# A change to a kernel

A Trainium2 kernel in raw Bass. Each change is traced through the code before it is run; then its result is given, and at the end why.

## The inputs

From the reference program:

~~~python
kernel_name = 'mk_xattn_ffn_d2_seqx_r8_54e696'
~~~

The reference program's inputs, by name, type and shape:

~~~text
x: float32 [32, 128, 128]
ctx_1024: float32 [32, 128, 128]
L0_xattn_w_q: float32 [128, 128]
L0_xattn_b_q: float32 [128]
L0_xattn_w_k: float32 [128, 128]
L0_xattn_b_k: float32 [128]
L0_xattn_w_v: float32 [128, 128]
L0_xattn_b_v: float32 [128]
L0_xattn_w_o: float32 [128, 128]
L0_xattn_b_o: float32 [128]
L0_ffn_gate_w: float32 [8, 128]
L0_ffn_expert_w: float32 [8, 128, 128]
L1_xattn_Wq: float32 [128, 128]
L1_xattn_bq: float32 [128]
L1_xattn_Wk: float32 [128, 128]
L1_xattn_bk: float32 [128]
L1_xattn_Wv: float32 [128, 128]
L1_xattn_bv: float32 [128]
L1_xattn_Wo: float32 [128, 128]
L1_xattn_bo: float32 [128]
L1_ffn_router_w: float32 [128, 8]
L1_ffn_gate_proj: float32 [8, 128, 352]
L1_ffn_up_proj: float32 [8, 128, 352]
L1_ffn_down_proj: float32 [8, 352, 128]
~~~

## The kernel

This version passes the check below. Parts that the changes do not touch are left out, as marked.

~~~python
import math
from contextlib import ExitStack
import concourse.bass as bass
from concourse import mybir
ALU = mybir.AluOpType
ACT = mybir.ActivationFunctionType
AX_X = mybir.AxisListType.X
F32 = mybir.dt.float32
BF16 = mybir.dt.bfloat16
FP16 = mybir.dt.float16
I32 = mybir.dt.int32
B = 32
T = 128
D = 128
H = 16
DH = D // H
G = 4
NG = B // G
GT = G * T
VW = DH + 1
WIDE_BUFS = 3
H2 = H // 2
# ... lines 23 to 28 stand in the diff
QK_IN = 16 * 2 * 2 * 2 * len(RUNS)
STORED = 16
C4 = 4
NC = H // C4
E = 8
F = 352
FCH = ((0, 128), (128, 128), (256, 96))
SLOTS = 2 * B + E
ROW = D + 2
LIST = B * T + T
SPARE = 2 * B * T
PAD = LIST // T // 3
NEG = -1e30
EPS = 1e-5
def earlier(count):
    return max(count, 0) if isinstance(count, int) else count
# ... lines 45 to 58 left out
def all_groups(eng, body, count=NG):
    for n in range(count):
        body(Group(n // 2, n % 2))
def middle_groups(eng, body, count=NG):
    for n in range(1, count - 1):
        body(Group(n // 2, n % 2))
def seq(n):
    return 0 <= n < B
# ... lines 67 to 91 left out
BMAX = 4
ROWS = 3
# ... lines 94 to 98 left out
FIRST, LAST = Group(0, 0), Group(NG // 2 - 1, 1)
# ... lines 100 to 115 left out
def build(nc, a, out):
    ctx = ExitStack()
    in_use = []
    def sem(name):
        in_use.append(nc.alloc_semaphore(name=name))
        return in_use[-1]
# ... lines 122 to 127 left out
    with ctx:
        def sb(name, shape, dt=F32, to=ctx):
            return to.enter_context(nc.sbuf_tensor(name, shape, dt))
        banks = ctx.enter_context(nc.psum_tensor("bank", [128, 8 * 512], F32))
        bank = [banks[:, i * 512:(i + 1) * 512] for i in range(8)]
# ... lines 133 to 142 left out
        all_tokens = sb("all_tokens", [128, 128], BF16)
# ... lines 144 to 160 left out
        filled = nc.alloc_semaphore(name="filled")
        expert1_w = sb("expert1_w", [128, E * (2 * F + len(FCH) * D)])
        gate_up_w = expert1_w[:, 0:E * 2 * F].rearrange("p (e k f) -> p e k f", e=E, k=2)
        down_w = expert1_w[:, E * 2 * F:].rearrange("p (e c d) -> p e c d", e=E, c=len(FCH))
# ... lines 165 to 176 stand in the diff
        values = [sb(f"values{l}", [128, B, D], to=attn) for l in range(2)]
        wide_values = [sb(f"wide_values{p}", [128, H2, 3, VW], to=attn) for p in range(WIDE_BUFS)]
        early_in = [[nc.alloc_semaphore(name=f"early_in{l}{g}") for g in range(QK_BUFS)] for l in range(2)]
        def load_side(eng, l, g, side, signal):
            tile, src, runs = (qq, q_parts[g], RUNS) if side == "q" else (kk, k_parts[l][g], K_RUNS)
            for slot, part, count in runs:
                by_half = src[part:part + count].rearrange("c d (a i) t -> a (c d) i t", a=2)
                for s in range(2):
                    row = s * HALF + slot * DH
                    for u in range(2):
                        heads = slice(u * C4, (u + 1) * C4)
# ... lines 188 to 193 stand in the diff
                load_side(eng, l, g, side, early_in[l][g])
        def row_stats(dve, g, src, ln):
# ... lines 196 to 219 left out
        class Norm:
            def __init__(self, name, own):
# ... lines 222 to 225 left out
                self.stats_s, self.mv_s, self.veps_s, self.rstd_s, self.shift_s, self.xn_s = (
                    sem(f"{name}_{k}") for k in ("stats", "mv", "veps", "rstd", "shift", "xn"))
        def rows(x, g):
            return x[bass.ds(g.n * G, G)].rearrange("b t d -> t b d")
# ... lines 230 to 236 stand in the diff
            kq_ps, v_ps = sem("pj_kq_ps"), sem("pj_v_ps")
            part0, rest0, part1, part2, v_sum = (sem(f"pj_{k}") for k in ("part0", "rest0", "part1", "part2", "v_sum"))
            with ExitStack() as own, nc.Block() as block:
                two = lambda k, shape, dt=F32: [sb(f"pj_{k}{p}", shape, dt, own) for p in range(2)]
                ln = Norm("pj_ln", own)
                c_g = [sb(f"pj_c{k}", [128, G, D], to=own) for k in range(C_BUFS)]
                c_t, x_t = two("ct", [128, GT]), two("xt", [128, GT])
                parts = {i: [sb(f"pj_parts{p}{i}", [128, 3, GT], BF16, own) for p in range(2)] for i in (0, KEYS)}
                rest = [sb(f"pj_rest{i}", [128, GT], to=own) for i in range(3)]
                ct_bank, xt_bank, kq_bank, v_bank, w_bank = bank[0], bank[1], bank[2:5], bank[5:7], bank[7]
                w_raw = [sb(f"w_raw{i}", [128, D], to=own) for i in range(5)]
# ... lines 248 to 254 stand in the diff
                by_column = lambda name: a[name].partition_broadcast(128)
                FIRST_IN, REST_IN = 16 * 10, 16 * 15
# ... lines 257 to 262 left out
                def kept_before(eng, g, i):
                    if i in out_of:
                        eng.wait_ge(stored[out_of[i][0]][g.p], earlier(g.turn * STORED))
                @block.sync
                def _(sp):
# ... lines 268 to 275 left out
                    def store(g):
                        for i in (0, KEYS):
                            side, to = out_of[i]
# ... lines 279 to 292 left out
                    for k in range(2):
                        from_rows = a["L1_xattn_Wo"][k * HALF:(k + 1) * HALF].rearrange("(u r) n -> u (r n)", u=2)
                        for j in range(C4):
                            row = k * HALF + j * 2 * DH
                            later_on(wo[1][row:row + 2 * DH, :], from_rows[:, j * DH * D:(j + 1) * DH * D])
                    later_on(bq[1][:], by_row("L1_xattn_bq"))
                    later_on(bo[1][:], by_column("L1_xattn_bo"))
                    for n in range(NG):
# ... lines 301 to 306 stand in the diff
                def _(pe):
                    def turn_context(g):
                        pe.wait_ge(c_in[g.n % C_BUFS], g.n // C_BUFS * 16 + 16)
                        pe.wait_ge(c_kept, earlier(g.n))
                        for t in range(G):
                            mm = pe.transpose(ct_bank[:, t * T:(t + 1) * T], c_g[g.n % C_BUFS][:, t, :], ident[:])
                        mm.then_inc(c_turned, 1)
                    def turn_rows(g):
                        pe.wait_ge(ln.xn_s, g.n + 1)
                        pe.wait_ge(x_kept, earlier(g.n))
                        for t in range(G):
                            mm = pe.transpose(xt_bank[:, t * T:(t + 1) * T], ln.xn[g.p][:, t, :], ident[:])
                        mm.then_inc(x_turned, 1)
                    def turn_weights(*some):
                        for i, (w, n) in enumerate(some):
                            mm = pe.transpose(w_bank[:, i * D:i * D + n], w, ident[0:n, 0:n])
                        mm.then_inc(w_turned, 1)
                    def products(g):
# ... lines 325 to 332 left out
                        for l in range(2):
                            pe.wait_ge(v_sum, earlier((g.n - 1) * 2 + l + 1))
                            for t in range(G):
                                mm = pe.matmul(v_bank[l][:, t * D:(t + 1) * D], c_t[g.p][:, t * T:(t + 1) * T], wv[l][:],
                                               start=True, stop=True)
                            mm.then_inc(v_ps, 1)
                    pe.wait_ge(made, 1)
# ... lines 340 to 404 left out
                def _(dve):
# ... lines 406 to 419 left out
                    def keep_values(g):
                        for l in range(2):
                            dve.wait_ge(v_ps, g.n * 2 + l + 1)
                            dve.tensor_tensor(
                                values[l][:, g.n * G:(g.n + 1) * G, :], v_bank[l][:].rearrange("t (b d) -> t b d", b=G),
                                bv[l][:].unsqueeze(1).broadcast_to([128, G, D]), ALU.add).then_inc(v_sum, 1)
# ... lines 426 to 433 left out
                    for n in range(NG):
# ... lines 435 to 461 left out
                            dve.tensor_copy(gate0_w[:], w_bank[:, D:D + E])
# ... lines 463 to 470 stand in the diff
                        pool.wait_ge(part1, g.n * 3 + i + 1)
# ... lines 472 to 474 left out
                    pool.memset(ident[:], 0.0).then_inc(zeroed, 1)
                    pool.memset(minus_half[:], -0.5).then_inc(zeroed, 1)
                    pool.memset(epsilon[:], EPS).then_inc(zeroed, 1)
                    pool.memset(minus_one[:], -1.0).then_inc(zeroed, 1)
                    pool.wait_ge(zeroed, 4)
                    pool.affine_select(out=ident[:], in_=ident[:], compare_op=ALU.not_equal, fill=1.0, base=0,
                                       pattern=[[-1, 128]], channel_multiplier=1).then_inc(made, 1)
                    row_rstd(pool, FIRST, ln)
                    row_rstd(pool, FIRST.after(), ln)
# ... lines 484 to 492 stand in the diff
                    pool.memset(e_base[:], math.e)
# ... lines 494 to 506 stand in the diff
                                       pattern=[[1, 128]], channel_multiplier=-1)
                    pool.affine_select(out=later[:], in_=later[:], compare_op=ALU.is_ge, fill=NEG, base=0,
                                       pattern=[[-1, 128]], channel_multiplier=1)
                    pool.affine_select(out=earlier_tokens[:], in_=earlier_tokens[:], compare_op=ALU.is_gt, fill=0.0,
                                       base=0, pattern=[[1, 128]], channel_multiplier=-1)
                    for n in range(NG):
# ... lines 513 to 520 left out
        def attention_tiles(own):
            neg_max = [sb(f"nm{p}", [128, H], to=own) for p in range(2)]
            max_parts = [sb(f"mp{p}", [128, 2, HALF], BF16, own) for p in range(2)]
            max_t = [sb(f"mt{p}", [128, T], BF16, own) for p in range(3)]
            probs_pair = [sb(f"pr{u}", [128, 2 * C4 * T], to=own) for u in range(NC // 2)]
            probs = [probs_pair[c // 2][:, c % 2 * C4 * T:(c % 2 + 1) * C4 * T] for c in range(NC)]
            o_t = [sb(f"ot{p}", [128, 2 * T], to=own) for p in range(2)]
            rec = [sb(f"rc{p}", [128, H], to=own) for p in range(2)]
            o_n = [sb(f"on{p}", [128, D], to=own) for p in range(2)]
            o_nt = [sb(f"ont{p}", [128, T], to=own) for p in range(2)]
            return neg_max, max_parts, max_t, probs_pair, probs, o_t, rec, o_n, o_nt, sem("cleared")
        def attention(l, own, tiles, follower=None, ahead_of_it=None):
# ... lines 533 to 539 stand in the diff
            y_ps, y_s, zero_s, biased = s("y_ps"), s("y"), s("zero"), s("biased")
            wide_s = s("wide")
            PAIRS = NC // 2
            ST = 2 if causal else 3
            END = B + 3
# ... lines 545 to 551 stand in the diff
                turned, kept, sc_ps, small, laid_s = s("turned"), s("kept"), s("sc_ps"), s("small"), s("laid")
                both_s, count_ps, diff_s, share_s, weighed_s = s("both"), s("count_ps"), s("diff"), s("share"), s("weighed")
# ... lines 554 to 556 left out
                new = lambda name, shape, dt=F32: sb(f"rr{name}", shape, dt, own)
                both = {c: new(f"both{c}", [128, c + 1, E], BF16) for c in sorted({b.count for b in BATCHES})}
                free, base = new("free", [128, E]), new("base", [128, E])
                top1, expert_own = ahead_of_it(own)
                row = [new(f"row{p}", [128, 2, BMAX, ROW]) for p in range(ROWS)]
# ... lines 562 to 566 left out
                high, best, diff, den = [new(f"high{k}", [128, BMAX]) for k in range(2)], *(
# ... lines 568 to 573 left out
            def columns(n):
                return (n // G) % QK_BUFS, slice(n % G * T, (n % G + 1) * T)
            def score_banks(n, u):
                return lead_banks if n < AHEAD and u == 1 else s_banks
            def half(a, rows):
                return slice(a * HALF, a * HALF + rows)
# ... lines 580 to 603 stand in the diff
                        for k in range(2):
                            of = slice(k * HALF, (k + 1) * HALF)
                            sp.dma_start(future_h[to, k, :], future[of, :]).then_inc(halved, 16)
# ... lines 607 to 613 stand in the diff
                        for a in range(2):
                            to = pair[a].rearrange("p (j c) -> p j c", c=T)
                            pe.matmul(to[:, :, half(turn, HALF)], of[half(a, HALF), turn, :], ident4h[half(a, HALF), :, :],
                                      start=turn == 0, stop=False, skip_group_check=True)
# ... lines 618 to 627 stand in the diff
                        hide([s_pair[:, a * 512:(a + 1) * 512] for a in range(2)], future_h)
                    for j in range(C4):
                        for a in range(2):
                            mm = pe.matmul(s_pair[:, (a * C4 + j) * T:(a * C4 + j + 1) * T],
                                           qq[buf][half(a, PROD), u * C4 + j, t], kk[buf][half(a, PROD), u * C4 + j, t],
                                           start=not causal, stop=True, skip_group_check=causal)
                    mm.then_inc(s_ps, 1)
# ... lines 635 to 646 stand in the diff
                    pe.wait_ge(exp_s, earlier(k + 2 - ST))
                    to = [st_bank[(k + a) % ST] for a in range(2)]
                    hidden = causal and u == 1
                    if hidden:
# ... lines 651 to 661 stand in the diff
                        pe.wait_ge(zero_s, 1)
                    if c == 0:
# ... lines 664 to 669 left out
                    for j in range(C4):
                        mm = pe.matmul(o_bank[32 * j:32 * j + 2 * VW, c % 2 * T:(c % 2 + 1) * T],
                                       wide_values[n % WIDE_BUFS][:, c % 2 * C4 + j, c // 2:c // 2 + 2, :].rearrange("k s w -> k (s w)"),
                                       probs[c][:, j * T:(j + 1) * T], start=c == 0, stop=c // 2 == 1, skip_group_check=True)
                    mm.then_inc(pv_s, 1)
# ... lines 675 to 686 stand in the diff
                    pe.wait_ge(on_s, n + 1)
                    pe.matmul(m_bank[:, 0:D], o_nt[n % 2][:], wo[l][:], start=True, stop=True).then_inc(y_ps, 1)
                def turn_rows(bt, h):
                    pe.wait_ge(xn_s, bt.start + min(bt.count, G * h + G))
                    if bt.i == 0 and h == 0:
                        pe.wait_ge(top1.rest0, NG)
                    pe.wait_ge(placed_s, bt.i)
                    pe.wait_ge(kept, bt.halves_before + h)
                    for t in range(G):
                        mm = pe.transpose(r_bank[:, t * T:(t + 1) * T], row[bt.p][:, 0, G * h + t, 0:D], ident[:])
                    mm.then_inc(turned, 1)
                def score_rows(bt):
                    pe.wait_ge(kept, bt.halves_before + bt.halves)
                    for b in range(bt.count):
                        mm = pe.matmul(r_bank[:, b * E:(b + 1) * E], xn_t[:, b * T:(b + 1) * T], router_w[:],
                                       start=True, stop=True)
                    mm.then_inc(sc_ps, 1)
                def count_tokens(bt):
# ... lines 705 to 708 left out
                    for b in range(bt.count):
                        mm = pe.matmul(r_bank[:, (b + 1) * E:(bt.count + 1) * E].rearrange("t (b e) -> t b e", e=E),
                                       all_tokens[:], of[:, b:b + 1, :].broadcast_to([128, bt.count - b, E]),
                                       start=False, stop=True, skip_group_check=True)
                    mm.then_inc(count_ps, 1)
# ... lines 714 to 716 left out
                for n in range(-AHEAD, END):
# ... lines 718 to 721 left out
                    if causal and n == TURN_BACK:
                        top1.turn_back(pe, LAST)
                    if causal and n == TURN_QUERIES:
                        top1.turn_queries(pe, LAST)
                    if causal and n == QUERIES:
# ... lines 727 to 732 stand in the diff
                        if n == bt.counts():
                            count_tokens(bt)
# ... lines 735 to 737 left out
                    if seq(n - 1):
                        mix(n - 1, 2)
                        mix(n - 1, 3)
                    if seq(n - 2):
                        project_out(n - 2)
                    if seq(n + AHEAD):
                        scores(n + AHEAD, 1)
                    if seq(n):
# ... lines 746 to 753 stand in the diff
                    if not causal and n == HEAD_SCORE:
                        follower.score(pe, FIRST)
# ... lines 756 to 758 left out
                    if seq(n):
# ... lines 760 to 769 left out
            def on_scalar(act):
                def exponential(n, c):
                    act.wait_ge(st_ps, n * PAIRS + c // 2 + 1)
                    act.wait_ge(pv_s, earlier((n - 1) * NC + c + 1))
                    act.activation(probs[c], st_bank[(n * NC + c) % ST][:], ACT.Exp, scale=scale).then_inc(exp_s, 1)
# ... lines 775 to 778 left out
                def keep_normalised(n):
                    act.wait_ge(on_ps, n + 1)
                    act.wait_ge(y_ps, earlier(n - 1))
# ... lines 782 to 788 stand in the diff
                    act.wait_ge(sc_ps, bt.i)
                    act.copy(xn_t[:, h * GT:(h + 1) * GT], r_bank[:]).then_inc(kept, 1)
                def lay_rows(bt, h):
                    some = slice(G * h, G * h + G)
                    act.wait_ge(xn_s, bt.start + G * h + G)
                    act.copy(row[bt.p][:, 1, some, 0:D], row[bt.p][:, 0, some, 0:D]).then_inc(laid_s, 1)
# ... lines 795 to 798 left out
                def high(n):
                    high_half, _, of = halves_of_maxima(n)
                    act.wait_ge(max_s, (n + 1) * PAIRS)
                    act.wait_ge(mt_ps, earlier(n - 1))
                    act.copy(high_half, of).then_inc(hi_s, 1)
                def apply(bt, b):
# ... lines 805 to 808 left out
                    act.activation(row[bt.p][:, 0, b, 0:D], x_res[:, n, :], ACT.Identity, scale=rstd[:, n:n + 1],
                                   bias=shift[:, n:n + 1]).then_inc(xn_s, 1)
# ... lines 811 to 820 stand in the diff
                        if n == bt.counts():
# ... lines 822 to 825 left out
                    if seq(n):
# ... lines 827 to 837 left out
                    if causal and n == REST:
                        top1.query_second(act, LAST)
                    if seq(n - 1):
                        keep_output(n - 1)
                    for bt in BATCHES if causal else ():
                        for b in range(bt.count):
                            if n == bt.applies(b) and b % G < 2:
# ... lines 845 to 853 stand in the diff
                            if n == bt.applies(b) and b % G >= 2:
# ... lines 855 to 868 left out
            def clear_vector(dve):
# ... lines 870 to 872 left out
                dve.tensor_scalar(base[:], tile_no[:, 0:E], float(LIST), None, ALU.mult).then_inc(no_s, 1)
# ... lines 874 to 876 left out
            def on_vector(dve):
# ... lines 878 to 882 left out
                def reduce_pair(n, u):
                    dve.wait_ge(s_ps, n * PAIRS + u + 1)
# ... lines 885 to 889 left out
                def normalise(n):
# ... lines 891 to 897 left out
                    dve.tensor_tensor(o_n[n % 2][:].rearrange("q (h u d) -> q h u d", u=2, d=DH), view[:, :, :, 0:DH],
                                      dens.broadcast_to([128, H2, 2, DH]), ALU.mult).then_inc(norm_s, 1)
                def add(n):
                    dve.wait_ge(y_ps, n + 1)
                    dve.tensor_tensor(x_res[:, n, :], m_bank[:, 0:D], x_res[:, n, :], ALU.add).then_inc(y_s, 1)
                def low(n):
                    high_half, low_half, of = halves_of_maxima(n)
                    dve.wait_ge(hi_s, n + 1)
                    dve.tensor_tensor(low_half, of, high_half, ALU.subtract).then_inc(split_s, 1)
                def stats(n):
                    dve.wait_ge(y_s, n + 1)
# ... lines 909 to 923 left out
                def choose(bt, part):
# ... lines 925 to 937 left out
                    if part == 2:
                        step(dve.tensor_tensor(ranked[:, some], left[:, some], wide(high[1]), ALU.is_ge))
                        dve.wait_ge(share_s, bt.i)
                        dve.tensor_tensor(diff[:, some], high[1][:, some], high[0][:, some], ALU.subtract).then_inc(diff_s, 1)
# ... lines 942 to 946 left out
                def locate(bt, part):
# ... lines 948 to 955 left out
                    if part == 1:
# ... lines 957 to 962 left out
                        dve.tensor_tensor(row[bt.p][:, 1, some, D:D + 1], den[:, some].unsqueeze(2),
                                          row[bt.p][:, 0, some, D:D + 1], ALU.mult).then_inc(weighed_s, 1)
# ... lines 965 to 1037 left out
                if causal:
                    dve.wait_ge(no_s, len(both) + 1)
# ... lines 1040 to 1045 stand in the diff
                        follower.stats(dve, FIRST)
                    if not causal and n == HEAD_ROUTE:
                        follower.route(dve, FIRST)
                    if causal and n == TURN_BACK:
                        top1.add(dve, LAST)
# ... lines 1051 to 1058 stand in the diff
                        dve.wait_ge(biased, (n - 2) // G + 1)
                    if seq(n - 2):
# ... lines 1061 to 1070 left out
                    if n == -1:
                        dve.wait_ge(max_s, AHEAD * PAIRS)
# ... lines 1073 to 1098 left out
            def on_gpsimd(pool):
                def mask(n):
                    pool.wait_ge(exp_s, n * NC + 2)
                    pool.affine_select(out=probs_pair[0][:], in_=probs_pair[0][:], compare_op=ALU.is_ge, fill=0.0, base=0,
                                       pattern=[[0, 2 * C4], [1, T]], channel_multiplier=-1).then_inc(masked_s, 1)
                def bias(g):
                    x = x_res[:, g * G:(g + 1) * G, :]
                    pool.tensor_tensor(x, x, bo[0][:].unsqueeze(1).broadcast_to([128, G, D]), ALU.add).then_inc(biased, 1)
# ... lines 1107 to 1111 left out
                def split(n):
                    high_half, low_half, of = halves_of_maxima(n)
                    pool.wait_ge(max_s, (n + 1) * PAIRS)
                    pool.wait_ge(mt_ps, earlier(n - 1))
                    pool.tensor_copy(high_half, of).then_inc(hi_s, 1)
                    pool.wait_ge(hi_s, n + 1)
                    pool.tensor_tensor(low_half, of, high_half, ALU.subtract).then_inc(split_s, 1)
# ... lines 1119 to 1124 left out
                def tag(bt):
                    pool.wait_ge(moved[bt.p], bt.sent_before)
                    pool.iota(row[bt.p][:, :, 0:bt.count, D + 1:ROW].bitcast(I32), pattern=[[1, 2], [2, bt.count], [1, 1]],
                              base=bt.start * 2, channel_multiplier=2 * B).then_inc(tagged, 1)
                def move(bt, b, k):
# ... lines 1130 to 1135 left out
                    pool.indirect_dma_start(
                        sorted_in[:], bass.IndirectOffsetOnAxis(ap=place_i[bt.p][:, k, b:b + 1], axis=0),
                        row[bt.p][:, k, b, :], None).then_inc(moved[bt.p], 16)
# ... lines 1139 to 1146 left out
                for n in range(-AHEAD, END):
# ... lines 1148 to 1159 stand in the diff
                        row_rstd(pool, FIRST, follower.ln)
                    moves(n, 0)
                    if causal and n == POWER:
                        row_rstd(pool, LAST, top1.q_ln)
# ... lines 1164 to 1195 left out
        def experts0(own, cross):
            s = lambda name: sem(f"e0_{name}")
            q_out = [s(f"q_out{p}") for p in range(2)]
# ... lines 1199 to 1201 left out
            hot_ps, chosen_s, y_ps, y_s, z_ps, z_s = s("hot_ps"), s("chosen"), s("y_ps"), s("y"), s("z_ps"), s("z")
# ... lines 1203 to 1221 left out
            def turn_back(pe, g):
                if g.n == 0:
                    pe.wait_ge(cross.y_s, B)
                pe.wait_ge(y_s, g.n + 1)
                pe.wait_ge(z_s, earlier(g.n))
                for t in range(G):
                    mm = pe.transpose(z_bank(g)[:, t * T:(t + 1) * T], y_t[:, t * T:(t + 1) * T], ident[:])
                mm.then_inc(z_ps, 1)
            def turn_queries(pe, g):
                if g.n == 0:
                    pe.wait_ge(cross.norm_s, B)
                pe.wait_ge(q_ln.xn_s, g.n + 1)
                pe.wait_ge(q_kept, earlier(g.n))
                for t in range(G):
                    mm = pe.transpose(qt_bank(g)[:, t * T:(t + 1) * T], q_ln.xn[g.p][:, t, :], ident[:])
                mm.then_inc(q_turned, 1)
            def queries(pe, g):
                if g.n == 0:
                    pe.wait_ge(cross.ot_s, B)
# ... lines 1241 to 1246 left out
            def query_parts(act, g):
                act.wait_ge(q_ps, g.n + 1)
                act.wait_ge(q_out[g.p], earlier(g.turn * STORED))
# ... lines 1250 to 1276 left out
            def store_queries(sp, g):
                sp.wait_ge(part2, g.n + 1)
                store_parts(sp, q_parts[g.n], parts[g.p][:], q_out[g.p])
            def turn(pe, g):
                if g.n == 0:
                    pe.wait_ge(cross.max_s, B * (NC // 2))
                pe.wait_ge(ln.xn_s, g.n + 1)
                pe.wait_ge(kept, earlier(g.n))
                for t in range(G):
                    mm = pe.transpose(t_bank[:, t * T:(t + 1) * T], ln.xn[g.p][:, t, :], ident[:])
                mm.then_inc(turned, 1)
            def score(pe, g):
                pe.wait_ge(kept, g.n + 1)
                pe.wait_ge(tie_s, earlier(g.n))
                for t in range(G):
                    mm = pe.matmul(sc_bank[:, t * E:(t + 1) * E], xn_t[g.p][:, t * T:(t + 1) * T], gate0_w[:],
                                   start=True, stop=True)
                mm.then_inc(sc_ps, 1)
            def spread(pe, g, e):
                if g.n == 0 and e == 0:
                    pe.wait_ge(cross.exp_s, B * NC)
# ... lines 1298 to 1300 left out
                for t in range(G):
                    mm = pe.matmul(hot_bank[e % 2][:, t * T:(t + 1) * T],
                                   hot[g.p][:, t, e:e + 1].broadcast_to([128, 128]), ident4[:, 0, :],
                                   start=True, stop=True)
                mm.then_inc(hot_ps, 1)
# ... lines 1306 to 1331 left out
            def on_sync(sp):
                def early(g):
                    sp.wait_ge(q_out[g % 2], STORED * (g // 2 + 1))
# ... lines 1335 to 1345 left out
                sp.wait_ge(late_out, STORED * NG)
                load_weights()
                for g in sorted(range(QK_BUFS), key=lambda g: (g - NG) % QK_BUFS):
                    sp.wait_ge(cross.st_ps, (NG - QK_BUFS + (g - NG) % QK_BUFS + 1) * G * (NC // 2))
# ... lines 1350 to 1359 left out
            def on_gpsimd(pool):
# ... lines 1361 to 1368 left out
                pool.wait_ge(cross.pv_s, B * NC)
                pool.memset(padding, 0.0).then_inc(blank, 1)
                pool.wait_ge(blank, 1)
                pool.iota(padding[:, :, ROW - 1:ROW].bitcast(I32), pattern=[[1, PAD], [1, 1]], base=SPARE,
                          channel_multiplier=PAD).then_inc(tagged, 1)
# ... lines 1374 to 1410 left out
            def on_tensor(pe):
                def expert(g, e):
                    pe.wait_ge(chosen_s, g.n * E + e + 1)
                    if e == 0:
                        pe.wait_ge(y_s, earlier(g.n))
# ... lines 1416 to 1438 left out
            def on_scalar(act):
                def keep_sum(g):
                    act.wait_ge(y_ps, (g.n + 1) * E)
                    act.wait_ge(z_ps, earlier(g.n))
                    act.copy(y_t[:], y_bank[:]).then_inc(y_s, 1)
# ... lines 1444 to 1474 left out
        def run_experts(routed, mine):
            s = lambda name: sem(f"ex_{name}")
# ... lines 1477 to 1510 left out
            def on_gpsimd(pool):
                def send(q):
                    pool.wait_ge(begun, earlier(q.m - 1))
                    pool.wait_ge(y_s, q.m + 1)
# ... lines 1515 to 1524 left out
            def on_tensor(pe):
                def turn(g):
# ... lines 1527 to 1530 left out
                    mm.then_inc(turned, 1)
                def gate_up(q):
# ... lines 1533 to 1536 left out
                    for free_again, to, w0, ready in ((silu_s, gate_bank, 0, gate_ps), (hidden_s, up_bank, F, up_ps)):
# ... lines 1538 to 1541 left out
                        mm.then_inc(ready, 1)
                def down(q, e):
                    pe.wait_ge(hidden_s, q.m + 1)
                    pe.wait_ge(y_s, earlier(q.m - 1))
# ... lines 1546 to 1744 left out
~~~

## The check

Each version is built for the chip and then run in the instruction-level simulator with its race detector on. The run must end, and the outputs must be finite and agree with the reference within bounds. A version can fail by a data race, a semaphore race, a deadlock, NaN or inf, wrong values, a read of memory that it has not written, or a refusal by the build. The simulator fills memory that was never written with NaN and refuses most reads of bytes that still belong to an earlier tile.

## Change 1, to the kernel above

~~~diff
--- before.py
+++ after.py
@@ -23,6 +23,8 @@
 RUNS = ((0, 0, 3), (3, 0, 2), (5, 0, 1))
 K_RUNS = ((0, 0, 3), (3, 1, 2), (5, 2, 1))
 PROD = 6 * DH
+WITH_MAX = PROD + 2
+MAX_IN = 16 * 2
 HALF = 64
 AHEAD = 3
 QK_BUFS = 3
@@ -165,12 +167,12 @@
         late_keys = expert1_w[:].bitcast(BF16)
         late_keys = [late_keys[:, g * 3 * GT:(g + 1) * 3 * GT].rearrange("p (c t) -> p c t", c=3) for g in range(NG)]
         late_out, halved = nc.alloc_semaphore(name="late_out"), nc.alloc_semaphore(name="halved")
+        ones_in = nc.alloc_semaphore(name="ones_in")
         stored = {side: [nc.alloc_semaphore(name=f"stored_{side}{p}") for p in range(2)] for side in "kq"}
         gate_w, up_w = gate_up_w[:, :, 0, :], gate_up_w[:, :, 1, :]
         router_w = sb("router_w", [128, E])
         tile_expert, tile_row = sb("tile_expert", [128, SLOTS], I32), sb("tile_row", [128, SLOTS], I32)
         weights_in = nc.alloc_semaphore(name="weights_in")
-        pick = sb("pick", [128, H2, T], BF16)
         attn = ExitStack()
         qq = [sb(f"qq{p}", [128, H2, GT], BF16, attn) for p in range(QK_BUFS)]
         kk = [sb(f"kk{p}", [128, H2, GT], BF16, attn) for p in range(QK_BUFS)]
@@ -188,6 +190,10 @@
                         eng.dma_start(tile[g % QK_BUFS][row:row + count * DH, heads], by_half[s][:, heads]).then_inc(signal, 16)
         def store_parts(eng, to, tile, signal):
             eng.dma_start(to.rearrange("c d h t -> (d h) c t"), tile).then_inc(signal, 16)
+        def load_maxima(eng, g, t, max_t, signal):
+            for a in range(2):
+                row = a * HALF + PROD
+                eng.dma_start(qq[g % QK_BUFS][row:row + 2, :, t], max_t[a * HALF:a * HALF + 2 * H2, :]).then_inc(signal, 16)
         def load_early(eng, l, g):
             for side in "kq":
                 eng.wait_ge(stored[side][g % 2], STORED * (g // 2 + 1))
@@ -230,7 +236,7 @@
         def project():
             KEYS, C_BUFS = 2, 4
             first_in, rest_in = sem("pj_first_in"), sem("pj_rest_in")
-            zeroed, made, counted, picked = sem("pj_zeroed"), sem("pj_made"), sem("pj_counted"), sem("pj_picked")
+            zeroed, made, counted, one_made = sem("pj_zeroed"), sem("pj_made"), sem("pj_counted"), sem("pj_one_made")
             w_turned, w_kept, w_ordered = sem("pj_w_turned"), sem("pj_w_kept"), sem("pj_w_ordered")
             x_in, c_in = [sem(f"pj_x_in{n}") for n in range(NG)], [sem(f"pj_c_in{k}") for k in range(C_BUFS)]
             c_turned, x_turned, c_kept, x_kept = sem("pj_c_turned"), sem("pj_x_turned"), sem("pj_c_kept"), sem("pj_x_kept")
@@ -248,7 +254,6 @@
                 qk_raw = [sb(f"qk_raw{i}", [128, D], to=own) for i in range(2)]
                 e_raw = sb("e_raw", [128, E, D], to=own)
                 g_raw = sb("g_raw", [E, D], to=own)
-                pick_few = sb("pick_few", [128, H2], BF16, own)
                 items = [(wk[0], bk[0]), (wk[1], bk[1]), (wq[0], bq[0])]
                 out_of = {0: ("k", k_parts[0]), KEYS: ("q", q_parts)}
                 by_row = lambda name: a[name].rearrange("(h d) -> d h", d=DH)
@@ -301,6 +306,12 @@
                         if n + C_BUFS < NG:
                             load(Group((n + C_BUFS) // 2, (n + C_BUFS) % 2))
                         store(Group(n // 2, n % 2))
+                        if n == 0:
+                            sp.wait_ge(one_made, 1)
+                            for tile in kk:
+                                for a_half in range(2):
+                                    row = a_half * HALF + PROD
+                                    sp.dma_start(tile[row:row + 2, :, :], all_tokens[0:HALF, :]).then_inc(ones_in, 16)
                         if n in (C_BUFS, C_BUFS + 1):
                             load_early(sp, 0, n - C_BUFS)
                 @block.tensor
@@ -463,8 +474,6 @@
                         if n == 4:
                             dve.wait_ge(counted, 1)
                             dve.tensor_copy(tile_no[:], tile_no_i[:])
-                            dve.wait_ge(picked, 4)
-                            dve.tensor_copy(pick[:], pick_few[:].unsqueeze(2).broadcast_to([128, H2, T]))
                 @block.gpsimd
                 def _(pool):
                     def cut(g, i):
@@ -484,9 +493,8 @@
                     pool.memset(ident4[:], 0.0).then_inc(zeroed, 1)
                     pool.memset(future[:], 0.0).then_inc(zeroed, 1)
                     pool.memset(later[:], 0.0).then_inc(zeroed, 1)
-                    pool.memset(pick_few[:], 0.0).then_inc(zeroed, 1)
                     pool.memset(earlier_tokens[:], 1.0).then_inc(zeroed, 1)
-                    pool.memset(all_tokens[:], 1.0)
+                    pool.memset(all_tokens[:], 1.0).then_inc(one_made, 1)
                     pool.iota(tile_no_i[:], pattern=[[1, SLOTS]], base=0, channel_multiplier=0).then_inc(counted, 1)
                     for t in range(G):
                         pool.memset(odd_slot[:, t:t + 1], float(t * PAD * T))
@@ -494,13 +502,7 @@
                     pool.memset(pool_cell[:], 0.0)
                     for e in range(E):
                         pool.memset(rank[:, :, e], float(E - e))
-                    pool.wait_ge(zeroed, 9)
-                    for i in range(4):
-                        if i:
-                            pool.wait_ge(picked, i)
-                        pool.affine_select(out=pick_few[:], in_=pick_few[:], compare_op=ALU.not_equal, fill=1.0,
-                                           base=-(i // 2 * HALF + i % 2 * H2), pattern=[[-1, H2]],
-                                           channel_multiplier=1).then_inc(picked, 1)
+                    pool.wait_ge(zeroed, 8)
                     pool.affine_select(out=ident4[:], in_=ident4[:], compare_op=ALU.not_equal, fill=1.0, base=0,
                                        pattern=[[0, 4], [-1, 128]], channel_multiplier=1)
                     pool.affine_select(out=future[:], in_=future[:], compare_op=ALU.is_ge, fill=NEG, base=0,
@@ -533,7 +535,7 @@
             causal = l == 1
             scale = DH ** -0.5
             s = lambda name: sem(f"a{l}_{name}")
-            qk_in = [s(f"qk_in{p}") for p in range(QK_BUFS)]
+            qk_in, max_in = early_in[l], [s(f"max_in{p}") for p in range(2)]
             s_ps, max_s, hi_s, split_s, mt_ps, mt_s = s("s_ps"), s("max"), s("hi"), s("split"), s("mt_ps"), s("mt")
             st_ps, exp_s, masked_s, pv_s = s("st_ps"), s("exp"), s("masked"), s("pv")
             ot_s, ot_ps, rec_s, norm_s, on_ps, on_s = s("ot"), s("ot_ps"), s("rec"), s("norm"), s("on_ps"), s("on")
@@ -545,7 +547,7 @@
             neg_max, max_parts, max_t, probs_pair, probs, o_t, rec, o_n, o_nt, cleared = tiles
             s_banks, lead_banks, st_bank, o_bank, ot_bank, m_bank = (
                 banks[:, 0:1024], banks[:, 2 * 512:4 * 512] if causal else banks[:, 5 * 512:7 * 512], bank[2:2 + ST], bank[5], bank[6], bank[7])
-            max_bank = m_bank[:, 0:T // 2].bitcast(BF16)
+            max_bank = ot_bank[:, 2 * T:2 * T + T // 2].bitcast(BF16)
             if causal:
                 r_bank = bank[4]
                 stats_s, mv_s, veps_s, power_s, rstd_s, xn_s = s("stats"), s("mv"), s("veps"), s("power"), s("rstd"), s("xn")
@@ -580,24 +582,36 @@
             def halves_of_maxima(n):
                 return (*(max_parts[n % 2][:, :, k * H2:(k + 1) * H2].rearrange("q a (u j) -> q a u j", u=2) for k in range(2)),
                         neg_max[n % 2][:].rearrange("q (u a j) -> q a u j", u=2, a=2))
+            def send_maxima(eng, n):
+                buf, t = columns(n)
+                eng.wait_ge(mt_s, n + 1)
+                load_maxima(eng, n // G, t, max_t[n % 3], max_in[n % 2])
             def on_sync(sp):
                 def load(g):
                     sp.wait_ge(st_ps, (g - QK_BUFS + 1) * G * PAIRS)
-                    if causal and g == QK_BUFS + 1:
-                        top1.store_queries(sp, LAST)
-                    if causal:
-                        sp.wait_ge(top1.q_out[g % 2], STORED * (g // 2 + 1))
-                    else:
-                        for side in "kq":
-                            sp.wait_ge(stored[side][g % 2], STORED * (g // 2 + 1))
+                    for side in "kq":
+                        sp.wait_ge(stored[side][g % 2], STORED * (g // 2 + 1))
                     for side in "kq":
                         load_side(sp, l, g, side, qk_in[g % QK_BUFS])
+                def load_some(g, side):
+                    if g == QK_BUFS + 1 and side == "k":
+                        top1.store_queries(sp, LAST)
+                    sp.wait_ge(st_ps, (g - QK_BUFS + 1) * G * PAIRS)
+                    if side == "q":
+                        sp.wait_ge(top1.q_out[g % 2], STORED * (g // 2 + 1))
+                    load_side(sp, l, g, side, qk_in[g % QK_BUFS])
                 if not causal:
                     load_early(sp, l, QK_BUFS - 1)
-                for g in range(QK_BUFS, NG):
+                for g in range(QK_BUFS, NG) if not causal else ():
                     load(g)
-                    for later_g in range(2 * (g - QK_BUFS), min(2 * (g - QK_BUFS) + 2, NG)) if not causal else ():
+                    for later_g in range(2 * (g - QK_BUFS), min(2 * (g - QK_BUFS) + 2, NG)):
                         store_parts(sp, k_parts[1][later_g], late_keys[later_g], late_out)
+                for n in range(B) if causal else ():
+                    send_maxima(sp, n)
+                    if n % G == 2 and QK_BUFS <= (n + 6) // G < NG:
+                        load_some((n + 6) // G, "k")
+                    if n % G == 3 and QK_BUFS <= (n + 5) // G < NG:
+                        load_some((n + 5) // G, "q")
                 if not causal:
                     for a in range(2):
                         to = slice(a * HALF, (a + 1) * HALF)
@@ -607,7 +621,7 @@
                             sp.dma_start(later_h[to, k, :], later[of, :]).then_inc(halved, 16)
                         sp.dma_start(ident4h[to, :, :], ident4[0:HALF, :, 0:HALF]).then_inc(halved, 16)
                 for g in range(NG - QK_BUFS, NG):
-                    sp.wait_ge(qk_in[g % QK_BUFS], g // QK_BUFS * QK_IN)
+                    sp.wait_ge(qk_in[g % QK_BUFS], (g // QK_BUFS + 1) * QK_IN)
             def on_tensor(pe):
                 def hide(pair, of):
                     for turn in range(2):
@@ -618,10 +632,7 @@
                 def scores(n, u):
                     buf, t = columns(n)
                     if u == 0 and n % G == 0:
-                        if n // G < QK_BUFS:
-                            pe.wait_ge(early_in[l][n // G], QK_IN)
-                        else:
-                            pe.wait_ge(qk_in[buf], n // G // QK_BUFS * QK_IN)
+                        pe.wait_ge(qk_in[buf], (n // G // QK_BUFS + 1) * QK_IN)
                     pe.wait_ge(max_s, earlier(n * PAIRS + u - (n < AHEAD)))
                     s_pair = score_banks(n, u)
                     if causal:
@@ -635,12 +646,14 @@
                 def turn_maxima(n):
                     pe.wait_ge(split_s, n + 1)
                     pe.wait_ge(mt_s, n)
-                    pe.wait_ge(y_s, earlier(n - 2))
+                    pe.wait_ge(norm_s, earlier(n - 3))
                     pe.transpose(max_bank, max_parts[n % 2][:].rearrange("q a r -> q (a r)"), ident4[:, 0, :]).then_inc(mt_ps, 1)
                 def scores_t(n, u):
                     buf, t = columns(n)
                     if u == 0:
-                        pe.wait_ge(mt_s, n + 1)
+                        pe.wait_ge(max_in[n % 2], MAX_IN * (n // 2 + 1))
+                    if not causal and n == 0 and u == 0:
+                        pe.wait_ge(ones_in, 16 * 2 * QK_BUFS)
                     if causal and n == 0 and u == 0:
                         pe.wait_ge(max_s, AHEAD * PAIRS)
                     k = n * NC + u * 2
@@ -651,11 +664,9 @@
                         hide(to, later_h)
                     for j in range(C4):
                         for a in range(2):
-                            pe.matmul(to[a][:, j * T:(j + 1) * T], kk[buf][half(a, PROD), u * C4 + j, t],
-                                      qq[buf][half(a, PROD), u * C4 + j, t], start=not hidden, stop=False, skip_group_check=True)
-                        for a in range(2):
-                            mm = pe.matmul(to[a][:, j * T:(j + 1) * T], pick[half(a, HALF), u * C4 + j, :],
-                                           max_t[n % 3][half(a, HALF), :], start=False, stop=True, skip_group_check=True)
+                            mm = pe.matmul(to[a][:, j * T:(j + 1) * T], kk[buf][half(a, WITH_MAX), u * C4 + j, t],
+                                           qq[buf][half(a, WITH_MAX), u * C4 + j, t], start=not hidden, stop=True,
+                                           skip_group_check=hidden)
                     mm.then_inc(st_ps, 1)
                 def mix(n, c):
                     if n == 0 and c == 0:
@@ -675,12 +686,12 @@
                 def turn_output(n):
                     pe.wait_ge(ot_s, n + 1)
                     pe.wait_ge(norm_s, n)
+                    pe.wait_ge(mt_s, min(n + 4, B))
                     for a in range(2):
                         mm = pe.transpose(ot_bank[:, a * T:(a + 1) * T], o_t[n % 2][:, a * T:(a + 1) * T], ident[:])
                     mm.then_inc(ot_ps, 1)
                 def turn_normalised(n):
                     pe.wait_ge(norm_s, n + 1)
-                    pe.wait_ge(mt_s, min(n + 3, B))
                     pe.wait_ge(y_s, n)
                     pe.transpose(m_bank[:, 0:T], o_n[n % 2][:], ident[:]).then_inc(on_ps, 1)
                 def project_out(n):
@@ -727,6 +738,8 @@
                         top1.queries(pe, LAST)
                     if seq(n):
                         scores_t(n, 0)
+                    if seq(n + 2):
+                        turn_maxima(n + 2)
                     if seq(n - 2):
                         turn_normalised(n - 2)
                     for bt in BATCHES if causal else ():
@@ -746,8 +759,6 @@
                         scores_t(n, 1)
                     if seq(n - 1):
                         turn_output(n - 1)
-                    if seq(n + 1):
-                        turn_maxima(n + 1)
                     for bt in BATCHES if causal else ():
                         if n == bt.scores():
                             score_rows(bt)
@@ -782,7 +793,7 @@
                     act.copy(o_nt[n % 2][:], m_bank[:, 0:T]).then_inc(on_s, 1)
                 def keep_maxima(n):
                     act.wait_ge(mt_ps, n + 1)
-                    act.wait_ge(st_ps, earlier((n - 2) * PAIRS))
+                    act.wait_ge(max_in[(n - 3) % 2], MAX_IN * ((earlier(n - 3) + 2) // 2) if n >= 3 else 0)
                     act.copy(max_t[n % 3][:], max_bank).then_inc(mt_s, 1)
                 def keep_rows(bt, h):
                     act.wait_ge(turned, bt.halves_before + h + 1)
@@ -811,10 +822,12 @@
                 if causal:
                     act.wait_ge(cleared, 2)
                 for n in range(-AHEAD, END):
+                    if causal and seq(n + 2):
+                        high(n + 2)
                     if seq(n):
                         exponential(n, 0)
-                    if causal and seq(n + 2):
-                        high(n + 2)
+                    if seq(n + 2):
+                        keep_maxima(n + 2)
                     if seq(n - 2):
                         keep_normalised(n - 2)
                     for bt in BATCHES if causal else ():
@@ -845,9 +858,6 @@
                                 apply(bt, b)
                     if seq(n):
                         exponential(n, 2)
-                    if seq(n + 1):
-                        keep_maxima(n + 1)
-                    if seq(n):
                         exponential(n, 3)
                     for bt in BATCHES if causal else ():
                         for b in range(bt.count):
@@ -1040,6 +1050,8 @@
                 for n in range(-AHEAD, END):
                     if seq(n - 2):
                         normalise(n - 2)
+                    if causal and seq(n + 2):
+                        low(n + 2)
                     if seq(n + AHEAD):
                         reduce_pair(n + AHEAD, 0)
                     if not causal and n == HEAD_STATS:
@@ -1051,8 +1063,6 @@
                         top1.query_stats(dve, LAST)
                     if causal and n == REST:
                         top1.query_rest(dve, LAST)
-                    if causal and seq(n + 2):
-                        low(n + 2)
                     if causal and n - 2 == B - G:
                         dve.wait_ge(top1.biased, NG)
                     if not causal and seq(n - 2) and (n - 2) % G == 0:
@@ -1148,12 +1158,14 @@
                     for bt in BATCHES if causal else ():
                         if n == bt.applies(0):
                             power(bt)
+                    if not causal and seq(n + 2):
+                        split(n + 2)
                     if seq(n + 1):
                         widen(n + 1)
                     if causal and seq(n):
                         mask(n)
                     if not causal and seq(n + 2):
-                        split(n + 2)
+                        send_maxima(pool, n + 2)
                     if not causal and seq(n) and n % G == 0:
                         bias(n // G)
                     if not causal and n == HEAD_POWER:
~~~

### Trace

1. Hunks in order.
 - New constants WITH_MAX = 50 and MAX_IN = 32.
 - `ones_in` is added and the `pick` tile removed.
 - `load_maxima` sends 16 rows of `max_t` into rows 48..49 and 112..113 of `qq`.
 - `picked` and `pick_few` go; `one_made` comes, and six DMAs put ones into `kk`.
 - `zeroed` is awaited at 8 in place of 9.
 - `qk_in` becomes `early_in[l]`; `max_in` has two semaphores.
 - `max_bank` moves from `m_bank` (bank 7) into columns 256..319 of `ot_bank` (bank 6).
 - `send_maxima` is added and the causal loads are split into `load_some`.
 - The PE waits in `scores`, `turn_maxima`, `scores_t`, `turn_output` and `turn_normalised` change, and `turn_maxima` moves to n + 2, right after `scores_t(n, 0)`.
 - ACT, DVE and Pool move `keep_maxima`, `high`, `low` and `split`.

2. Ones and `zeroed`. Do six DMAs fit? `all_tokens[0:HALF, :]` is 64 × 128 = 8192 elements, and `tile[row:row + 2, :, :]` is 2 × 8 × 512 = 8192. `later_on(wo[1][row:row + 2 * DH, :], ...)` already pairs [16, 128] with [2, 1024], so unequal shapes of equal count can build. The increments total 6 × 16 = 96, and the wait is 16*2*3 = 96. The memset of `all_tokens` is awaited through `one_made`. `zeroed` counts ident, minus_half, epsilon, minus_one, ident4, future, later and earlier_tokens, which is 8. Both agree.

3. The layout of the maxima. After the transpose, row a*64 + k*8 + (u*4 + j) holds part k of a head. The source's 16 rows go to dst [2, 8, 128], so row 48 gets the high parts and row 49 the low parts, head u*4 + j in the second dim. `half(a, WITH_MAX)` gives 50 partitions from 0 or 64, below the next half. The sum against ones equals the former `pick` product. `load_side` fills rows 0..47 (six slots of 8), so it does not touch the new rows.

4. `qk_in`. Per group there are 2 sides × 3 runs × 2 × 2 = 24 DMAs, 384 = QK_IN. Groups 0, 3 and 6 on one semaphore reach 384, 768 and 1152, and the wait `(n // G // QK_BUFS + 1) * QK_IN` gives the same. The final waits at g = 5, 6, 7 give 768, 1152, 1152. They agree.

5. `max_in`: can DMA m + 2 fill the count for DMA m? DMA m + 2 needs `mt_s` at m + 3, hence `turn_maxima(m + 2)`, which PE issues after `scores_t(m, 0)` has waited on `max_in[m % 2]` at 32*(m//2 + 1). So DMA m is complete before DMA m + 2 starts. ACT's `keep_maxima(3)` waits `max_in[0]` at 32, (4) waits `max_in[1]` at 32, (5) waits `max_in[0]` at 64: each is the DMA that read the same `max_t` slot. That closes the semaphore question.

6. Could SP block in the causal layer? k loads come at n = 6, 10, 14, 18, 22 (groups 3..7) and q loads one later. Group 4's k load at n = 10 first does `top1.store_queries(sp, LAST)`, which waits `part2`. `send_maxima(11)` stands behind it, needed by `scores_t(11, 0)`. The value of REST is in lines left out, so nothing is settled here.

7. `max_bank` in bank 6 against the output transposes. `turn_maxima(m)` in turn n = m - 2 waits `norm_s` ≥ m - 3, which covers `normalise(n - 2)`, the reader of the last `turn_output` issued. `turn_output(n - 1)` waits `mt_s` ≥ min(n + 3, B), which covers `keep_maxima(n + 2)`. At n = 10: `turn_maxima(12)` waits norm_s 9, and `turn_output(9)` waits mt_s 13. At the end the wait is 32. These two users of bank 6 exclude each other.

8. Who else uses bank 6? For layer 0, `lead_banks` is `banks[:, 5 * 512:7 * 512]`, which is banks 5 and 6. `score_banks` returns it when `n < AHEAD and u == 1`, so `scores(0, 1)`, `scores(1, 1)` and `scores(2, 1)` write there. With a = 1 the columns are (4 + j)*128, i.e. all 512 columns of bank 6, the 64 of `max_bank` among them. The old place, bank 7, was outside this pair. Is there an order now?

9. Turn n = -3: `scores(0, 0)` and `scores(0, 1)`; DVE reduces both, so `max_s` = 2. Turn n = -2 on PE: `seq(n)` is false; `turn_maxima(0)` runs as `seq(0)` holds. Its waits are split_s ≥ 1, mt_s ≥ 0 and norm_s ≥ 0; split_s needs max_s ≥ 2, so the read of `scores(0, 1)` is over and this write is safe. It puts the transposed maxima into bank 6 and increments `mt_ps`. ACT's `keep_maxima(0)` then waits mt_ps ≥ 1 and copies `max_bank`.

10. Still in turn -2, `if seq(n + AHEAD): scores(n + AHEAD, 1)` gives `scores(1, 1)` on PE. Its wait is `pe.wait_ge(max_s, earlier(n * PAIRS + u - (n < AHEAD)))` = 2 + 1 - 1 = 2, already met before `turn_maxima(0)` could run. The group wait on `qk_in` applies only at u == 0. `scores` holds no wait on `mt_s`, and `mix`, `project_out` and `turn_output`, which stand nearby, are off at negative n. `turn_output`'s `mt_s` wait first runs at n = 1.

11. So PE may write all of bank 6 while, or before, ACT copies columns 256..319 of it. Does PE order help? It only orders PE's own two writes: the matmul lands after the transpose, and says nothing of ACT's read. The Trainium skill's PSUM page states that a TensorE write together with a ScalarE read on one bank and quadrant is a collision error and that hardware does not arbitrate. The same happens in turn -1: `turn_maxima(1)`, then `scores(2, 1)` with max_s ≥ 4 against `keep_maxima(1)`. DVE's read of `scores(1, 1)` in that bank is likewise not ordered with ACT's copy.

12. Is layer 1 touched? There `lead_banks` is `banks[:, 2 * 512:4 * 512]`, apart from bank 6, so the clash belongs to layer 0 alone.

13. Weighing: the unordered pair of steps 9 to 11 stands on every schedule, in the first turns of layer 0, as no wait joins `keep_maxima(0)` to `scores(1, 1)`. Wrong maxima or wrong outputs could follow from it, but the race is met first. The possible block of step 6 lies later and is unsettled. The forecast is a data race on bank 6 between ACT's read of `max_bank` and PE's lead scores.

Verdict before the run: it fails with a data race (chance of passing: 5 in 100).

### Result

The version failed with a data race.

~~~text
PsumBankConflict: PSUM bank conflict (core 0): Activation READ(bank) and the earlier PE WRITE(bank) both use PSUM bank 6, partitions 0-31, and nothing orders them: the earlier instruction is PE instruction #198 and engine Activation is only synchronized with PE instructions through #190.
Prior Instruction I-2750 :  PE Matmult out=[dt.float32@bank_set+3456:[[4096, 128], [1, 128]]] in=[dt.bfloat16@kk0_set+265856:[[4096, 48], [1, 128]], dt.bfloat16@qq0_set+265856:[[4096, 48], [1, 128]]] start_tensor_calc=True stop_tensor_calc=True tile_size=(64, 128) tile_position=(64, 0)  update:S[a0_s_ps]++1
Current Instruction I-12014 : ACT TensorCopy wait:S[a0_max_in1]>=0 out=[dt.bfloat16@mt0_set:[[128, 128], [1, 128]]] in=[dt.bfloat16@bank_set+6656:[[8192, 128], [1, 128]]]  update:S[a0_mt]++1
~~~

## Trying a fix

Steps 8 to 11 found it. PE's `bank_set+3456`, from `kk0_set` at head slot 7, is `scores(1, 1)`; ACT's bf16 `bank_set+6656`, copied to `mt0_set`, is `keep_maxima(0)`. `scores` must wait for the copy; layer 0's `scores(2, 1)` needs the same.

~~~diff
--- before.py
+++ after.py
@@ -635,4 +635,6 @@
                         pe.wait_ge(qk_in[buf], (n // G // QK_BUFS + 1) * QK_IN)
                     pe.wait_ge(max_s, earlier(n * PAIRS + u - (n < AHEAD)))
+                    if not causal and n < AHEAD and u == 1:
+                        pe.wait_ge(mt_s, n)
                     s_pair = score_banks(n, u)
                     if causal:
~~~

`scores(1, 1)` now waits for `mt_s` at 1 and `scores(2, 1)` at 2. `turn_maxima(0)` and `turn_maxima(1)` precede them on PE and depend only on earlier scores, so the waits add no cycle in the printed code. DVE's reads follow the new matmuls, and `split_s` orders them before the next transpose. The main remaining risk is SP blocking in `top1.store_queries` in layer 1, which rests on left-out lines. Chance of passing: 80 in 100.

The patched version passed the check.

The pass confirms that the two `mt_s` waits order the lead scores after ACT's copies; the patched version was not run on a chip. It cures the fault, giving up the overlap of `scores(1, 1)` and `scores(2, 1)` with those copies. The forecast's "depend only on earlier scores" is false: `turn_maxima` also needs Pool's `split`, and `turn_maxima(1)` needs `mt_s` at 1. Neither needs a later score. The risk named for SP was a guess at left-out lines.

## Why change 1 failed

The deciding rule is the one in the message and on the PSUM page of the Trainium skill: accesses by two engines to one bank and quadrant must be ordered. Before the change `max_bank` lay in bank 7, outside layer 0's lead pair, so `scores` needed no `mt_s` wait. The page says hardware does not arbitrate, and the matmuls also overwrite the maxima, so the result on a chip can be wrong too.

The trace in hindsight. The forecast was right, and steps 8 to 11 decided it. Step 6 rested on left-out lines (REST, `part2`). The repair leaves that code unchanged and passes, so the simulator shows no block there. The same pass covers the `max_in`, `qk_in` and `ones_in` counts of steps 2, 4 and 5 in the simulator. In the patched version the pair of turn -1, `scores(2, 1)` against `keep_maxima(1)`, is ordered by `mt_s` at 2. DVE's read of `scores(1, 1)`, named in step 11, now comes after `keep_maxima(0)`, and `turn_maxima(1)` waits for it through `split_s`.

To carry over. When a PSUM tile moves to another bank, list every alias of that bank, warm-up score banks included, and for each two accesses from different engines to one quadrant of that bank, reads against reads included, find the waits that order them, in either direction.
